# Overlapping the start of the top MLP with the last chunk of the interaction layers: weight rounding, feature loads and the final sums reordered across the engines, with some constants renamed

A Trainium2 kernel in raw Bass, reviewed for correctness before it was run.

## The reference

~~~python
import numpy as np
import jax
import jax.numpy as jnp
def _softmax(x, axis=-1):
    return jax.nn.softmax(x, axis=axis)
def _gelu(x):
    return jax.nn.gelu(x, approximate=True)
def _silu(x):
    return jax.nn.silu(x)
def _sigmoid(x):
    return jax.nn.sigmoid(x)
def _layernorm(x, axis=-1, eps=1e-05):
    m = jnp.mean(x, axis=axis, keepdims=True)
    v = jnp.var(x, axis=axis, keepdims=True)
    return (x - m) / jnp.sqrt(v + eps)
def _scatter_add(tgt, idx, src, axis=0):
    return tgt.at[idx].add(src)
def _segment_sum(src, seg, n):
    return jax.ops.segment_sum(src, seg, n)
kernel_name = 'mk_dlrm_tower_d1_rec_r8_4e9ac8'
def setup_inputs(seed: int=0):
    np.random.seed(seed)
    _w = jnp.asarray
    def _rec_inputs():
        import jax
        import jax.numpy as jnp
        _tk = jax.random.key(seed)
        dense_ctx = jax.random.normal(jax.random.fold_in(_tk, 190), (2048, 16), jnp.float32)
        ids = jnp.stack([jax.random.randint(jax.random.fold_in(_tk, 200 + f), (2048,), 0, v, jnp.int32) for f, v in enumerate([1250, 1250, 12500, 1250, 125000, 1000, 1250, 1250, 125000, 1250, 1250, 1250, 1000, 1250, 1250, 12500, 1000, 12500, 1250, 12500, 1250, 1250, 12500, 1250, 12500, 125000, 12500, 125000, 125000, 1000, 12500, 1250, 1000, 1250, 125000, 12500, 1000, 1250, 1250])], axis=1)
        tbl_0 = 0.05 * jax.random.normal(jax.random.fold_in(_tk, 500 + 0), (1250, 16), jnp.float32)
        tbl_1 = 0.05 * jax.random.normal(jax.random.fold_in(_tk, 500 + 1), (1250, 16), jnp.float32)
        tbl_2 = 0.05 * jax.random.normal(jax.random.fold_in(_tk, 500 + 2), (12500, 16), jnp.float32)
        tbl_3 = 0.05 * jax.random.normal(jax.random.fold_in(_tk, 500 + 3), (1250, 16), jnp.float32)
        tbl_4 = 0.05 * jax.random.normal(jax.random.fold_in(_tk, 500 + 4), (125000, 16), jnp.float32)
        tbl_5 = 0.05 * jax.random.normal(jax.random.fold_in(_tk, 500 + 5), (1000, 16), jnp.float32)
        tbl_6 = 0.05 * jax.random.normal(jax.random.fold_in(_tk, 500 + 6), (1250, 16), jnp.float32)
        tbl_7 = 0.05 * jax.random.normal(jax.random.fold_in(_tk, 500 + 7), (1250, 16), jnp.float32)
        tbl_8 = 0.05 * jax.random.normal(jax.random.fold_in(_tk, 500 + 8), (125000, 16), jnp.float32)
        tbl_9 = 0.05 * jax.random.normal(jax.random.fold_in(_tk, 500 + 9), (1250, 16), jnp.float32)
        tbl_10 = 0.05 * jax.random.normal(jax.random.fold_in(_tk, 500 + 10), (1250, 16), jnp.float32)
        tbl_11 = 0.05 * jax.random.normal(jax.random.fold_in(_tk, 500 + 11), (1250, 16), jnp.float32)
        tbl_12 = 0.05 * jax.random.normal(jax.random.fold_in(_tk, 500 + 12), (1000, 16), jnp.float32)
        tbl_13 = 0.05 * jax.random.normal(jax.random.fold_in(_tk, 500 + 13), (1250, 16), jnp.float32)
        tbl_14 = 0.05 * jax.random.normal(jax.random.fold_in(_tk, 500 + 14), (1250, 16), jnp.float32)
        tbl_15 = 0.05 * jax.random.normal(jax.random.fold_in(_tk, 500 + 15), (12500, 16), jnp.float32)
        tbl_16 = 0.05 * jax.random.normal(jax.random.fold_in(_tk, 500 + 16), (1000, 16), jnp.float32)
        tbl_17 = 0.05 * jax.random.normal(jax.random.fold_in(_tk, 500 + 17), (12500, 16), jnp.float32)
        tbl_18 = 0.05 * jax.random.normal(jax.random.fold_in(_tk, 500 + 18), (1250, 16), jnp.float32)
        tbl_19 = 0.05 * jax.random.normal(jax.random.fold_in(_tk, 500 + 19), (12500, 16), jnp.float32)
        tbl_20 = 0.05 * jax.random.normal(jax.random.fold_in(_tk, 500 + 20), (1250, 16), jnp.float32)
        tbl_21 = 0.05 * jax.random.normal(jax.random.fold_in(_tk, 500 + 21), (1250, 16), jnp.float32)
        tbl_22 = 0.05 * jax.random.normal(jax.random.fold_in(_tk, 500 + 22), (12500, 16), jnp.float32)
        tbl_23 = 0.05 * jax.random.normal(jax.random.fold_in(_tk, 500 + 23), (1250, 16), jnp.float32)
        tbl_24 = 0.05 * jax.random.normal(jax.random.fold_in(_tk, 500 + 24), (12500, 16), jnp.float32)
        tbl_25 = 0.05 * jax.random.normal(jax.random.fold_in(_tk, 500 + 25), (125000, 16), jnp.float32)
        tbl_26 = 0.05 * jax.random.normal(jax.random.fold_in(_tk, 500 + 26), (12500, 16), jnp.float32)
        tbl_27 = 0.05 * jax.random.normal(jax.random.fold_in(_tk, 500 + 27), (125000, 16), jnp.float32)
        tbl_28 = 0.05 * jax.random.normal(jax.random.fold_in(_tk, 500 + 28), (125000, 16), jnp.float32)
        tbl_29 = 0.05 * jax.random.normal(jax.random.fold_in(_tk, 500 + 29), (1000, 16), jnp.float32)
        tbl_30 = 0.05 * jax.random.normal(jax.random.fold_in(_tk, 500 + 30), (12500, 16), jnp.float32)
        tbl_31 = 0.05 * jax.random.normal(jax.random.fold_in(_tk, 500 + 31), (1250, 16), jnp.float32)
        tbl_32 = 0.05 * jax.random.normal(jax.random.fold_in(_tk, 500 + 32), (1000, 16), jnp.float32)
        tbl_33 = 0.05 * jax.random.normal(jax.random.fold_in(_tk, 500 + 33), (1250, 16), jnp.float32)
        tbl_34 = 0.05 * jax.random.normal(jax.random.fold_in(_tk, 500 + 34), (125000, 16), jnp.float32)
        tbl_35 = 0.05 * jax.random.normal(jax.random.fold_in(_tk, 500 + 35), (12500, 16), jnp.float32)
        tbl_36 = 0.05 * jax.random.normal(jax.random.fold_in(_tk, 500 + 36), (1000, 16), jnp.float32)
        tbl_37 = 0.05 * jax.random.normal(jax.random.fold_in(_tk, 500 + 37), (1250, 16), jnp.float32)
        tbl_38 = 0.05 * jax.random.normal(jax.random.fold_in(_tk, 500 + 38), (1250, 16), jnp.float32)
        _rk = jax.random.fold_in(_tk, 7)
        W_top1 = 0.0606339 * jax.random.normal(jax.random.fold_in(_tk, 801), (272, 512), jnp.float32)
        W_top2 = 0.0441942 * jax.random.normal(jax.random.fold_in(_tk, 802), (512, 256), jnp.float32)
        W_top3 = 0.0625 * jax.random.normal(jax.random.fold_in(_tk, 803), (256, 1), jnp.float32)
        b_top1 = jnp.zeros((512,), jnp.float32)
        b_top2 = jnp.zeros((256,), jnp.float32)
        return (dense_ctx, ids, tbl_0, tbl_1, tbl_2, tbl_3, tbl_4, tbl_5, tbl_6, tbl_7, tbl_8, tbl_9, tbl_10, tbl_11, tbl_12, tbl_13, tbl_14, tbl_15, tbl_16, tbl_17, tbl_18, tbl_19, tbl_20, tbl_21, tbl_22, tbl_23, tbl_24, tbl_25, tbl_26, tbl_27, tbl_28, tbl_29, tbl_30, tbl_31, tbl_32, tbl_33, tbl_34, tbl_35, tbl_36, tbl_37, tbl_38, W_top1, b_top1, W_top2, b_top2, W_top3)
    dense_ctx, ids, tbl_0, tbl_1, tbl_2, tbl_3, tbl_4, tbl_5, tbl_6, tbl_7, tbl_8, tbl_9, tbl_10, tbl_11, tbl_12, tbl_13, tbl_14, tbl_15, tbl_16, tbl_17, tbl_18, tbl_19, tbl_20, tbl_21, tbl_22, tbl_23, tbl_24, tbl_25, tbl_26, tbl_27, tbl_28, tbl_29, tbl_30, tbl_31, tbl_32, tbl_33, tbl_34, tbl_35, tbl_36, tbl_37, tbl_38, W_top1, b_top1, W_top2, b_top2, W_top3 = _rec_inputs()
    def _L0_rec_setup():
        import jax, jax.numpy as jnp
        import numpy as np
        B, F0, D = (256, 39, 16)
        LAYER_SIZES = [128, 128, 128]
        key = jax.random.key(seed)
        ks = jax.random.split(key, 1 + 2 * len(LAYER_SIZES))
        inputs = jax.random.normal(ks[0], (B, F0, D), dtype=jnp.float32)
        out = {'inputs': inputs}
        field_nums = [F0]
        for i, size in enumerate(LAYER_SIZES):
            fk = field_nums[-1]
            fan_in = F0 * fk
            scale = np.sqrt(2.0 / (fan_in + size)).astype(np.float32)
            out[f'w{i}'] = jax.random.normal(ks[1 + 2 * i], (F0, fk, size), dtype=jnp.float32) * scale
            out[f'b{i}'] = jnp.zeros((size,), dtype=jnp.float32)
            field_nums.append(size // 2)
        return out
    _L0_rec_all = _L0_rec_setup()
    _L0_rec_in = {k: v for k, v in _L0_rec_all.items() if k in ('w0', 'w1', 'w2', 'b0', 'b1', 'b2')}
    del _L0_rec_all
    return {'dense_ctx': dense_ctx, 'ids': ids, 'tbl_0': tbl_0, 'tbl_1': tbl_1, 'tbl_2': tbl_2, 'tbl_3': tbl_3, 'tbl_4': tbl_4, 'tbl_5': tbl_5, 'tbl_6': tbl_6, 'tbl_7': tbl_7, 'tbl_8': tbl_8, 'tbl_9': tbl_9, 'tbl_10': tbl_10, 'tbl_11': tbl_11, 'tbl_12': tbl_12, 'tbl_13': tbl_13, 'tbl_14': tbl_14, 'tbl_15': tbl_15, 'tbl_16': tbl_16, 'tbl_17': tbl_17, 'tbl_18': tbl_18, 'tbl_19': tbl_19, 'tbl_20': tbl_20, 'tbl_21': tbl_21, 'tbl_22': tbl_22, 'tbl_23': tbl_23, 'tbl_24': tbl_24, 'tbl_25': tbl_25, 'tbl_26': tbl_26, 'tbl_27': tbl_27, 'tbl_28': tbl_28, 'tbl_29': tbl_29, 'tbl_30': tbl_30, 'tbl_31': tbl_31, 'tbl_32': tbl_32, 'tbl_33': tbl_33, 'tbl_34': tbl_34, 'tbl_35': tbl_35, 'tbl_36': tbl_36, 'tbl_37': tbl_37, 'tbl_38': tbl_38, 'W_top1': W_top1, 'b_top1': b_top1, 'W_top2': W_top2, 'b_top2': b_top2, 'W_top3': W_top3, 'L0_rec_w0': _L0_rec_in['w0'], 'L0_rec_w1': _L0_rec_in['w1'], 'L0_rec_w2': _L0_rec_in['w2'], 'L0_rec_b0': _L0_rec_in['b0'], 'L0_rec_b1': _L0_rec_in['b1'], 'L0_rec_b2': _L0_rec_in['b2']}
def reference(dense_ctx, ids, tbl_0, tbl_1, tbl_2, tbl_3, tbl_4, tbl_5, tbl_6, tbl_7, tbl_8, tbl_9, tbl_10, tbl_11, tbl_12, tbl_13, tbl_14, tbl_15, tbl_16, tbl_17, tbl_18, tbl_19, tbl_20, tbl_21, tbl_22, tbl_23, tbl_24, tbl_25, tbl_26, tbl_27, tbl_28, tbl_29, tbl_30, tbl_31, tbl_32, tbl_33, tbl_34, tbl_35, tbl_36, tbl_37, tbl_38, W_top1, b_top1, W_top2, b_top2, W_top3, L0_rec_w0, L0_rec_w1, L0_rec_w2, L0_rec_b0, L0_rec_b1, L0_rec_b2):
    import jax
    import jax.numpy as jnp
    def _L0_rec_ref(inputs, w0, w1, w2, b0, b1, b2):
        import jax, jax.numpy as jnp
        import numpy as np
        B, F0, D = (256, 39, 16)
        LAYER_SIZES = [128, 128, 128]
        x0 = inputs
        xk = inputs
        params = [(w0, b0), (w1, b1), (w2, b2)]
        n_layers = len(params)
        direct = []
        for idx, (W, b) in enumerate(params):
            z = jnp.einsum('bhd,bkd,hks->bsd', x0, xk, W) + b[None, :, None]
            z = jax.nn.relu(z)
            if idx != n_layers - 1:
                half = z.shape[1] // 2
                xk = z[:, :half, :]
                direct.append(z[:, half:, :])
            else:
                direct.append(z)
        logit = jnp.sum(jnp.concatenate(direct, axis=1), axis=-1)
        return logit
    e = jnp.stack([tbl_0[ids[:, 0]], tbl_1[ids[:, 1]], tbl_2[ids[:, 2]], tbl_3[ids[:, 3]], tbl_4[ids[:, 4]], tbl_5[ids[:, 5]], tbl_6[ids[:, 6]], tbl_7[ids[:, 7]], tbl_8[ids[:, 8]], tbl_9[ids[:, 9]], tbl_10[ids[:, 10]], tbl_11[ids[:, 11]], tbl_12[ids[:, 12]], tbl_13[ids[:, 13]], tbl_14[ids[:, 14]], tbl_15[ids[:, 15]], tbl_16[ids[:, 16]], tbl_17[ids[:, 17]], tbl_18[ids[:, 18]], tbl_19[ids[:, 19]], tbl_20[ids[:, 20]], tbl_21[ids[:, 21]], tbl_22[ids[:, 22]], tbl_23[ids[:, 23]], tbl_24[ids[:, 24]], tbl_25[ids[:, 25]], tbl_26[ids[:, 26]], tbl_27[ids[:, 27]], tbl_28[ids[:, 28]], tbl_29[ids[:, 29]], tbl_30[ids[:, 30]], tbl_31[ids[:, 31]], tbl_32[ids[:, 32]], tbl_33[ids[:, 33]], tbl_34[ids[:, 34]], tbl_35[ids[:, 35]], tbl_36[ids[:, 36]], tbl_37[ids[:, 37]], tbl_38[ids[:, 38]]], axis=1)
    z = _L0_rec_ref(e, L0_rec_w0, L0_rec_w1, L0_rec_w2, L0_rec_b0, L0_rec_b1, L0_rec_b2)
    z = z.reshape(z.shape[0], -1)
    h = jnp.concatenate([z, dense_ctx], axis=1)
    h = jnp.maximum(h @ W_top1 + b_top1, 0.0)
    h = jnp.maximum(h @ W_top2 + b_top2, 0.0)
    y = h @ W_top3
    return y
_drawn_inputs = setup_inputs
def setup_inputs(seed=0):
    import zlib
    import numpy as np
    out = dict(_drawn_inputs(seed))
    spreads = {'b_top1': (0.0, 2.0),
     'b_top2': (0.0, 2.0),
     'L0_rec_b0': (0.0, 0.339),
     'L0_rec_b1': (0.0, 0.527),
     'L0_rec_b2': (0.0, 0.8)}
    factors = {'tbl_0': 8.0,
     'tbl_1': 8.0,
     'tbl_2': 8.0,
     'tbl_3': 8.0,
     'tbl_4': 8.0,
     'tbl_5': 8.0,
     'tbl_6': 8.0,
     'tbl_7': 8.0,
     'tbl_8': 8.0,
     'tbl_9': 8.0,
     'tbl_10': 8.0,
     'tbl_11': 8.0,
     'tbl_12': 8.0,
     'tbl_13': 8.0,
     'tbl_14': 8.0,
     'tbl_15': 8.0,
     'tbl_16': 8.0,
     'tbl_17': 8.0,
     'tbl_18': 8.0,
     'tbl_19': 8.0,
     'tbl_20': 8.0,
     'tbl_21': 8.0,
     'tbl_22': 8.0,
     'tbl_23': 8.0,
     'tbl_24': 8.0,
     'tbl_25': 8.0,
     'tbl_26': 8.0,
     'tbl_27': 8.0,
     'tbl_28': 8.0,
     'tbl_29': 8.0,
     'tbl_30': 8.0,
     'tbl_31': 8.0,
     'tbl_32': 8.0,
     'tbl_33': 8.0,
     'tbl_34': 8.0,
     'tbl_35': 8.0,
     'tbl_36': 8.0,
     'tbl_37': 8.0,
     'tbl_38': 8.0,
     'L0_rec_w0': 8.0,
     'L0_rec_w1': 6.25,
     'L0_rec_w2': 4.662,
     'dense_ctx': 8.0}
    for name, (base, spread) in spreads.items():
        noise = np.random.default_rng([zlib.crc32(name.encode()), seed]).standard_normal(out[name].shape)
        drawn = base * np.exp(spread * noise) if base else spread * noise
        out[name] = jnp.asarray(drawn.astype(out[name].dtype))
    for name, factor in factors.items():
        out[name] = (out[name] * factor).astype(out[name].dtype)
    return out
~~~

## The kernel before

This version passed the check below.

~~~python
from contextlib import ExitStack
import concourse.bass as bass
import concourse.mybir as mybir
import numpy as np
B, F, D = 2048, 39, 16
S, H = 128, 64
N = B * D
CB = 32
CN = CB * D
CHUNKS = B // CB
FG = 128 // CB
GATHERS = -(-F // FG)
LAST_FG = F - (FG - 1) * GATHERS
SHIFTS = (F + 1) // 2
JT = 3
T0 = -(-SHIFTS // JT)
LAST0 = (SHIFTS - JT * (T0 - 1)) * F
XROWS = F + SHIFTS - 1
TK = -(-F // 2)
G0, GK = -(-T0 // 2), TK // 2
PAIR = 2
STORES = -(-F // GATHERS) + -(-(XROWS - F) // GATHERS)
WHOLE, BY_POOL, BY_DVE = "whole", "low parts by GpSimd", "low parts by VectorE"
KINDS = {
    0: [BY_POOL, BY_DVE, BY_POOL, WHOLE],
    1: [WHOLE, BY_POOL, WHOLE, BY_DVE, BY_POOL, WHOLE, BY_POOL, BY_DVE, BY_POOL, WHOLE],
}
KINDS[2] = KINDS[1]
WHOLE_SLOTS, POOL_SLOTS, SPLIT_SLOTS = 3, 2, 5
AFTER, OUT2, XA, OUT0 = 9, 5, 4, 5
T1, T2 = 512, 256
CTX = 16
MB = 512
MSTEPS = B // MB
STAGED = {0: 0, 1: T0, 2: T0 + TK}
TURNED = T0 + 2 * TK
ALL_TILES = TURNED + T0
class Group:
    def __init__(self, stage, chunk, g, counts):
        total = T0 if stage == 0 else TK
        self.stage, self.chunk, self.g, self.kind = stage, chunk, g, KINDS[stage][g]
        self.tiles = range(PAIR * g, min(PAIR * (g + 1), total))
        self.ends_layer = self.tiles[-1] == total - 1
        self.rows = 128 if stage else (LAST0 if self.ends_layer else JT * F)
        self.split = self.kind != WHOLE
        self.n = counts["all"]
        self.k = counts["split"]
        self.of_kind = counts[self.kind]
        counts["all"] += 1
        counts["split"] += self.split
        counts[self.kind] += 1
        self.slot = self.of_kind % {WHOLE: WHOLE_SLOTS, BY_POOL: POOL_SLOTS, BY_DVE: 1}[self.kind]
        self.split_slot = self.k % SPLIT_SLOTS
def plan():
    counts = dict.fromkeys(("all", "split", WHOLE, BY_POOL, BY_DVE), 0)
    order = [(0, 0)]
    for c in range(CHUNKS):
        order += [(1, c)] + [(0, c + 1)] * (c + 1 < CHUNKS) + [(2, c)]
    return {(stage, c): [Group(stage, c, g, counts) for g in range(len(KINDS[stage]))]
            for stage, c in order}
PLAN = plan()
EVERY = [g for gs in PLAN.values() for g in gs]
SPLITS = [g for g in EVERY if g.split]
WHOLES = [g for g in EVERY if not g.split]
LIKE = 2
PER = {"all": sum(map(len, KINDS.values())),
       "split": sum(k != WHOLE for ks in KINDS.values() for k in ks),
       BY_POOL: sum(k == BY_POOL for ks in KINDS.values() for k in ks),
       BY_DVE: sum(k == BY_DVE for ks in KINDS.values() for k in ks)}
assert (PER["all"] - PER["split"]) % WHOLE_SLOTS == 0
assert PER[BY_POOL] % POOL_SLOTS == 0 and PER["split"] % SPLIT_SLOTS == 0
WHOLE_TILE, SPLIT_TILE = {}, {}
for _stage in range(3):
    for _group in PLAN[_stage, 0]:
        for _t in _group.tiles:
            _to = SPLIT_TILE if _group.split else WHOLE_TILE
            _to[_stage, _t] = len(_to)
def tower(nc, table, ids, row_base, ctx_t, staged, wt1, wt1c, wt2, cols, out):
    f32, f32r, i32 = mybir.dt.float32, mybir.dt.float32r, mybir.dt.int32
    ALU, ACT, AX = mybir.AluOpType, mybir.ActivationFunctionType, mybir.AxisListType
    x0_dram = nc.dram_tensor("x0_rows", (XROWS, N), f32, kind="Internal").ap()
    feats_dram = nc.dram_tensor("feats_all", (128, 2, B), f32, kind="Internal").ap()
    with ExitStack() as stack:
        def sb(name, shape, dt=f32):
            return stack.enter_context(nc.sbuf_tensor(name, shape, dt))
        def bank(name, banks=1):
            return stack.enter_context(nc.psum_tensor(name, [128, banks * 512], f32))
        def sem(name):
            return stack.enter_context(nc.semaphore(name))
        w_whole = sb("w_whole", [128, len(WHOLE_TILE), S])
        w_high = sb("w_high", [128, len(SPLIT_TILE), S], f32r)
        w_low = sb("w_low", [128, len(SPLIT_TILE), S], f32r)
        cols_sb = sb("cols_sb", [128, 3 + T1 // 128 + 2 * (T2 // 128)])
        bias = [cols_sb[:, i:i + 1] for i in range(3)]
        bt1 = [cols_sb[:, 3 + i:4 + i] for i in range(4)]
        bt2 = [cols_sb[:, 7 + i:8 + i] for i in range(2)]
        wt3 = [cols_sb[:, 9 + i:10 + i] for i in range(2)]
        row_base_sb = sb("row_base_sb", [128, GATHERS], i32)
        ids_sb = [sb(f"ids{i}", [128, GATHERS], i32) for i in range(2)]
        index = [sb(f"index{i}", [128, GATHERS], i32) for i in range(2)]
        rows_sb = [sb(f"rows{i}", [128, GATHERS * D]) for i in range(2)]
        xh = [sb(f"xh{i}", [128, TK, CN]) for i in range(2)]
        xa = sb("xa", [JT * F, CN])
        xb = sb("xb", [JT * F, T0, CN])
        prod_whole = sb("prod_whole", [128, WHOLE_SLOTS, PAIR, CN])
        prod_pool = sb("prod_pool", [128, POOL_SLOTS, PAIR, CN])
        high = sb("high", [128, SPLIT_SLOTS, PAIR, CN], f32r)
        low = sb("low", [128, SPLIT_SLOTS, PAIR, CN], f32r)
        direct = sb("direct", [128, CN])
        last = sb("last", [128, CN])
        chunk_feats = [sb(f"chunk_feats{i}", [128, 2, CB]) for i in range(2)]
        stage_sb = xh[1][:, :, :].rearrange("p t n -> p (t n)")[:, 0:ALL_TILES * S].rearrange(
            "p (t s) -> p t s", s=S)
        flat = xh[0][:, :, :].rearrange("p t n -> p (t n)")
        n1, n2 = T1 // 128, T2 // 128
        wt1_sb = flat[:, 0:2 * T1].rearrange("p (i n) -> p i n", n=T1)
        wt2_sb = flat[:, 1024:1024 + n1 * T2].rearrange("p (i n) -> p i n", n=T2)
        wt1c_sb = flat[0:CTX, 2048:2048 + T1]
        ctx_sb = flat[0:CTX, 2560:2560 + B]
        feats = flat[:, 4608:4608 + 2 * B].rearrange("p (i b) -> p i b", b=B)
        h1 = xh[1][:, 0:n1, :]
        h2 = xh[1][:, n1:n1 + n2, :]
        y_sb = xh[1][0:1, 8:8 + MSTEPS, :]
        mlp_weights = [("wt1", wt1_sb), ("wt1c", wt1c_sb), ("wt2", wt2_sb)]
        def mlp_inputs(m):
            at = slice(m * MB, (m + 1) * MB)
            return [("feats", feats[:, :, at]), ("ctx", ctx_sb[:, at])]
        def split_places(weights, products):
            w = weights[:, :, :].rearrange("p t s -> p (t s)")
            x = products[:, :, :, :].rearrange("p s i n -> p (s i) n")
            return {"wt1": w[:, 0:2 * T1].rearrange("p (i n) -> p i n", n=T1),
                    "wt1c": w[0:CTX, 2 * T1:3 * T1],
                    "wt2": w[:, 3 * T1:3 * T1 + n1 * T2].rearrange("p (i n) -> p i n", n=T2),
                    "feats": [x[:, 0:2, :], x[:, 3:5, :]],
                    "ctx": [x[0:CTX, 2, :], x[0:CTX, 5, :]],
                    "h1": x[:, 6:6 + n1, :]}
        hi, lo = split_places(w_high, high), split_places(w_low, low)
        z = [bank(f"z{i}") for i in range(3)]
        xk = [bank("x1"), bank("x2")]
        xa_ps = bank("xa_ps")
        prod_dve = bank("prod_dve", PAIR)
        prod_dve_v = prod_dve[:, :].rearrange("p (i n) -> p i n", n=CN)
        z_h1 = [prod_dve[:, 0:512], prod_dve[:, 512:1024], xk[0][:, :], xk[1][:, :]]
        z_h2 = [z[0][:, :], z[1][:, :]]
        z_y = z[2][0:1, :]
        staged_loaded = [sem(f"staged{i}_loaded") for i in range(3)]
        cols_loaded = sem("cols_loaded")
        mlp_loaded = sem("mlp_loaded")
        w0_summed = sem("w0_summed")
        w_rounded = sem("w_rounded")
        w_ready = sem("w_ready")
        pads_cleared = sem("pads_cleared")
        ids_loaded = [sem(f"ids_loaded{i}") for i in range(2)]
        base_loaded = sem("base_loaded")
        index_ready = sem("index_ready")
        gather_begun = sem("gather_begun")
        gathered = [sem(f"gathered{i}") for i in range(2)]
        stored = [sem(f"stored{i}") for i in range(2)]
        xh_loaded = [sem(f"xh_loaded{i}") for i in range(2)]
        x0_loaded = sem("x0_loaded")
        xa_copied = sem("xa_copied")
        products_ready = sem("products_ready")
        high_ready = sem("high_ready")
        low_by_pool = sem("low_by_pool")
        low_by_dve = sem("low_by_dve")
        products_used = sem("products_used")
        relu_done = [sem(f"relu{i}_done") for i in range(3)]
        direct_summed = sem("direct_summed")
        feats_stored = [sem(f"feats_stored{i}") for i in range(2)]
        feats_loaded = [sem(f"feats_loaded{i}") for i in range(MSTEPS)]
        last_summed = sem("last_summed")
        mlp_high = sem("mlp_high")
        mlp_low = sem("mlp_low")
        inputs_high = sem("inputs_high")
        inputs_low = sem("inputs_low")
        hidden1_done = sem("hidden1_done")
        hidden1_relu = sem("hidden1_relu")
        hidden1_high = sem("hidden1_high")
        hidden1_low = sem("hidden1_low")
        hidden2_done = sem("hidden2_done")
        hidden2_relu = sem("hidden2_relu")
        y_done = sem("y_done")
        y_copied = sem("y_copied")
        y_stored = sem("y_stored")
        def groups(stage, c):
            return PLAN[stage, c if isinstance(c, int) else LIKE + (stage == 0)]
        def count(c, group, value, per):
            if isinstance(c, int):
                return value
            return (c - group.chunk) * PER[per] + value
        def wait_count(engine, semaphore, c, group, value, per):
            if value > 0:
                engine.wait_ge(semaphore, count(c, group, value, per))
        def wait_made(engine, stage, c):
            group = groups(stage, c)[-1]
            wait_count(engine, products_ready, c, group, group.n + 1, "all")
        def over_chunks(engine, step, tail=2):
            step(0, 0)
            step(1, 1)
            with engine.Fori(1, (CHUNKS - tail) // 2) as i:
                step(2 * i, 0)
                step(2 * i + 1, 1)
            for c in range(CHUNKS - tail, CHUNKS):
                step(c, c % 2)
        firsts = [g for stage in range(3) for g in PLAN[stage, 0]]
        N_GROUPS, N_SPLIT = len(firsts), sum(g.split for g in firsts)
        def weight_tiles(g):
            n = len(g.tiles)
            to = (SPLIT_TILE if g.split else WHOLE_TILE)[g.stage, g.tiles[0]]
            at = STAGED[g.stage] + g.tiles[0]
            return slice(to, to + n), stage_sb[:, at:at + n, :]
        block = stack.enter_context(nc.Block())
        @block.sync
        def _(sp):
            def load_ids(c, p):
                sp.dma_start(ids_sb[p][:, :], ids[bass.ds(c * 128, 128), :]).then_inc(ids_loaded[p], 16)
            def store_rows(c, p):
                sp.wait_ge(gathered[p], 8 * GATHERS * (c - p) + 16 * GATHERS)
                col = x0_dram[:, bass.ds(c * CN, CN)]
                for again in range(2):
                    for g in range(FG):
                        f0 = g * GATHERS
                        n = min(GATHERS, (XROWS - F if again else F) - f0)
                        if n > 0:
                            src = rows_sb[p][g * CB:(g + 1) * CB, 0:n * D]
                            dst = col[again * F + f0:again * F + f0 + n, :]
                            sp.dma_start(dst.rearrange("f (b d) -> b f d", d=D),
                                         src.rearrange("b (f d) -> b f d", d=D)
                                         ).then_inc(stored[p], 16)
            def load_pairs(c):
                col = x0_dram[:, bass.ds(c * CN, CN)]
                for jj in range(JT):
                    n = (SHIFTS - jj + JT - 1) // JT
                    at = slice(jj * F, (jj + 1) * F)
                    sp.dma_start(xa[at, :], col[0:F, :]).then_inc(x0_loaded, 16)
                    step = col.ap[0][0]
                    shifted = bass.AP(tensor=col.tensor, offset=col.offset + jj * step,
                                      ap=[[step, F], [JT * step, n], [1, CN]])
                    sp.dma_start(xb[at, 0:n, :], shifted).then_inc(x0_loaded, 16)
            def load_fields(c, p):
                col = x0_dram[:, bass.ds(c * CN, CN)]
                step = col.ap[0][0]
                for hh in range(2):
                    n = (F + 1 - hh) // 2
                    spread = bass.AP(tensor=col.tensor, offset=col.offset + hh * step,
                                     ap=[[0, H], [2 * step, n], [1, CN]])
                    sp.dma_start(xh[p][hh * H:(hh + 1) * H, 0:n, :], spread).then_inc(xh_loaded[p], 16)
            def store_feats(c, p):
                sp.wait_ge(direct_summed, c + 1)
                sp.wait_ge(last_summed, c + 1)
                sp.dma_start(feats_dram[:, :, bass.ds(c * CB, CB)],
                             chunk_feats[p][:, :, :]).then_inc(feats_stored[p], 16)
            def chunk(c, p):
                known = isinstance(c, int)
                store_rows(c, p)
                if not known or c + 2 < CHUNKS:
                    sp.wait_ge(index_ready, c + 1)
                    load_ids(c + 2, p)
                sp.wait_ge(stored[p], 8 * STORES * (c - p) + 16 * STORES)
                if not known or c >= 1:
                    wait_made(sp, 0, c - 1)
                load_pairs(c)
                if not known or c >= 2:
                    wait_made(sp, 2, c - 2)
                elif c == 1:
                    sp.wait_ge(pads_cleared, 2)
                load_fields(c, p)
                if not known or c >= 2:
                    store_feats(c - 2, p)
            load_ids(0, 0)
            sp.dma_start(row_base_sb[:, :], row_base).then_inc(base_loaded, 16)
            load_ids(1, 1)
            for i, (at, n) in enumerate([(0, T0), (TURNED, T0), (T0, TK), (T0 + TK, TK)]):
                sp.dma_start(stage_sb[:, at:at + n, :], staged[:, at:at + n, :]
                             ).then_inc(staged_loaded[max(i - 1, 0)], 16)
            sp.dma_start(cols_sb[:, :], cols).then_inc(cols_loaded, 16)
            over_chunks(sp, chunk)
            wait_made(sp, 2, CHUNKS - 2)
            for dst, src in ((wt1_sb, wt1), (wt2_sb, wt2), (wt1c_sb, wt1c), (ctx_sb, ctx_t)):
                sp.dma_start(dst, src).then_inc(mlp_loaded, 16)
            for c in range(CHUNKS - 2, CHUNKS):
                store_feats(c, c % 2)
            for p in range(2):
                sp.wait_ge(feats_stored[p], 16 * CHUNKS // 2)
            for m in range(MSTEPS):
                at = slice(m * MB, (m + 1) * MB)
                sp.dma_start(feats[:, :, at], feats_dram[:, :, at]).then_inc(feats_loaded[m], 16)
            sp.wait_ge(y_copied, MSTEPS)
            sp.dma_start(out.rearrange("(m b) o -> o m b", b=MB), y_sb).then_inc(y_stored, 16)
            sp.wait_ge(y_stored, 16)
        @block.gpsimd
        def _(pool):
            def begin_gather(c, p):
                pool.wait_ge(ids_loaded[p], 8 * (c - p) + 16)
                pool.tensor_tensor(index[p][:, :], ids_sb[p][:, :], row_base_sb[:, :],
                                   ALU.add).then_inc(index_ready, 1)
                if not isinstance(c, int) or c >= 2:
                    pool.wait_ge(stored[p], 8 * STORES * (c - p))
                pool.wait_ge(index_ready, c + 1)
                pool.sem_inc(gather_begun, 1)
            def gather(p, j):
                n = CB * (FG if j < LAST_FG else FG - 1)
                pool.indirect_dma_start(
                    rows_sb[p][0:n, j * D:(j + 1) * D], None, table,
                    bass.IndirectOffsetOnAxis(ap=index[p][0:n, j:j + 1], axis=0),
                ).then_inc(gathered[p], 16)
            def chunk(c, p):
                known = isinstance(c, int)
                gathers = [(c + 3, 1 - p)] if not known or c + 3 < CHUNKS else []
                if known and c == 0:
                    gathers.insert(0, (2, 0))
                left = [(at, q, j) for at, q in gathers for j in range(GATHERS)]
                stages = [(1, c), (0, c + 1), (2, c)]
                if known and c == CHUNKS - 1:
                    stages.pop(1)
                mine = [(g, at) for s, at in stages for g in groups(s, at) if g.kind == BY_POOL]
                for i, (g, at) in enumerate(mine):
                    low_parts(g, at)
                    for _ in range(-(-len(left) // (len(mine) - i))):
                        at, q, j = left.pop(0)
                        if j == 0:
                            begin_gather(at, q)
                        gather(q, j)
            def low_parts(g, c):
                wait_count(pool, high_ready, c, g, g.k + 1, "split")
                n = len(g.tiles)
                pool.tensor_tensor(
                    low[0:g.rows, g.split_slot, 0:n, :], prod_pool[0:g.rows, g.slot, 0:n, :],
                    high[0:g.rows, g.split_slot, 0:n, :].bitcast(f32), ALU.subtract,
                ).then_inc(low_by_pool, 1)
            pool.memset(xh[0][H:128, TK - 1, :], 0.0).then_inc(pads_cleared, 1)
            pool.wait_ge(pads_cleared, 1)
            pool.wait_ge(base_loaded, 16)
            for c in range(2):
                begin_gather(c, c)
                for j in range(GATHERS):
                    gather(c, j)
            pool.wait_ge(w_ready, N_SPLIT)
            pool.wait_ge(w_rounded, N_GROUPS)
            pool.memset(xh[1][H:128, TK - 1, :], 0.0).then_inc(pads_cleared, 1)
            pool.wait_ge(pads_cleared, 2)
            for g in groups(0, 0):
                if g.kind == BY_POOL:
                    low_parts(g, 0)
            over_chunks(pool, chunk, tail=4)
        @block.vector
        def _(dve):
            def low_parts(g, c):
                wait_count(dve, high_ready, c, g, g.k + 1, "split")
                n = len(g.tiles)
                dve.tensor_tensor(
                    low[0:g.rows, g.split_slot, 0:n, :], prod_dve_v[0:g.rows, 0:n, :],
                    high[0:g.rows, g.split_slot, 0:n, :].bitcast(f32), ALU.subtract,
                ).then_inc(low_by_dve, 1)
            def products(stage, c, spread, shared, after=None):
                owed = None
                for g in groups(stage, c):
                    if g.kind == WHOLE:
                        into = prod_whole[:, g.slot, :, :]
                        if g.of_kind >= WHOLE_SLOTS:
                            wait_count(dve, products_used, c, g,
                                       WHOLES[g.of_kind - WHOLE_SLOTS].n + 1, "all")
                    elif g.kind == BY_POOL:
                        into = prod_pool[:, g.slot, :, :]
                        wait_count(dve, low_by_pool, c, g, g.of_kind - POOL_SLOTS + 1, BY_POOL)
                    else:
                        into = prod_dve_v
                        wait_count(dve, low_by_dve, c, g, g.of_kind, BY_DVE)
                    n = len(g.tiles)
                    t = slice(g.tiles[0], g.tiles[0] + n)
                    dve.tensor_tensor(
                        into[0:g.rows, 0:n, :], spread[0:g.rows, t, :],
                        shared[0:g.rows, :].unsqueeze(1).broadcast_to([g.rows, n, CN]), ALU.mult,
                    ).then_inc(products_ready, 1)
                    if owed:
                        low_parts(owed, c)
                    owed = g if g.kind == BY_DVE else None
                    if g.g == AFTER and after:
                        after()
                assert not owed
            def sum_over_d(into, src, done):
                dve.tensor_reduce(into, src[:, :].rearrange("p (b d) -> p b d", d=D),
                                  axis=AX.X, op=ALU.add).then_inc(done, 1)
            def sum_last(c, p):
                dve.wait_ge(relu_done[2], c + 1)
                sum_over_d(chunk_feats[p][:, 1, :], last, last_summed)
            def sum_direct(c, p):
                dve.wait_ge(relu_done[1], 3 * c + 3)
                if not isinstance(c, int) or c >= 2:
                    dve.wait_ge(feats_stored[p], 8 * (c - p))
                sum_over_d(chunk_feats[p][:, 0, :], direct, direct_summed)
            def copy_y(m):
                dve.wait_ge(y_done, m + 1)
                dve.tensor_copy(y_sb[:, m, :], z_y).then_inc(y_copied, 1)
            def layer0(c):
                dve.wait_ge(x0_loaded, (c + 1) * 2 * JT * 16)
                dve.wait_ge(xa_copied, c + 1)
                products(0, c, xb, xa_ps)
            def chunk(c, p):
                dve.wait_ge(xh_loaded[p], 16 * (c - p) + 32)
                dve.wait_ge(relu_done[0], 3 * c + 2)
                begun = isinstance(c, int) and c == 0
                products(1, c, xh[p], xk[0], None if begun else lambda: sum_last(c - 1, 1 - p))
                if not (isinstance(c, int) and c == CHUNKS - 1):
                    layer0(c + 1)
                dve.wait_ge(relu_done[1], 3 * c + 2)
                products(2, c, xh[p], xk[1], lambda: sum_direct(c, p))
            dve.wait_ge(staged_loaded[0], 32)
            dve.tensor_tensor(stage_sb[:, 0:T0, :], stage_sb[:, 0:T0, :],
                              stage_sb[:, TURNED:TURNED + T0, :], ALU.add).then_inc(w0_summed, 1)
            for i, g in enumerate(firsts):
                if g.split:
                    to, src = weight_tiles(g)
                    dve.wait_ge(w_rounded, i + 1)
                    dve.tensor_tensor(w_low[:, to, :], src, w_high[:, to, :].bitcast(f32),
                                      ALU.subtract).then_inc(w_ready, 1)
            dve.wait_ge(pads_cleared, 1)
            layer0(0)
            over_chunks(dve, chunk)
            sum_last(CHUNKS - 1, 1)
            for i, (name, src) in enumerate(mlp_weights):
                dve.wait_ge(mlp_high, i + 1)
                dve.tensor_tensor(lo[name], src, hi[name].bitcast(f32),
                                  ALU.subtract).then_inc(mlp_low, 1)
            def inputs_low_parts(m):
                for i, (name, src) in enumerate(mlp_inputs(m)):
                    dve.wait_ge(inputs_high, 2 * m + i + 1)
                    dve.tensor_tensor(lo[name][m % 2], src, hi[name][m % 2].bitcast(f32),
                                      ALU.subtract).then_inc(inputs_low, 1)
            inputs_low_parts(0)
            for m in range(MSTEPS):
                if m + 1 < MSTEPS:
                    inputs_low_parts(m + 1)
                for j in range(n1):
                    dve.wait_ge(hidden1_relu, n1 * m + j + 1)
                    if m:
                        dve.wait_ge(hidden2_done, n2 * m)
                    dve.tensor_copy(hi["h1"][:, j, :], h1[:, j, :]).then_inc(hidden1_high, 1)
                    dve.wait_ge(hidden1_high, n1 * m + j + 1)
                    dve.tensor_tensor(lo["h1"][:, j, :], h1[:, j, :], hi["h1"][:, j, :].bitcast(f32),
                                      ALU.subtract).then_inc(hidden1_low, 1)
                if m:
                    copy_y(m - 1)
            copy_y(MSTEPS - 1)
        @block.tensor
        def _(pe):
            def contract(stage, c):
                if not (isinstance(c, int) and c == 0):
                    pe.wait_ge(relu_done[stage], (1 if stage == 2 else 3) * c)
                for g in groups(stage, c):
                    def mm(weights, table, src, i, is_last=False):
                        t = g.tiles[i]
                        return pe.matmul(
                            z[stage][:, :], weights[0:g.rows, table[stage, t], :],
                            src[0:g.rows, i, :], start=t == 0 and weights is not w_low and src is not lows,
                            stop=g.ends_layer and is_last)
                    every = range(len(g.tiles))
                    lows = None
                    if g.kind == WHOLE:
                        wait_count(pe, products_ready, c, g, g.n + 1, "all")
                        src = prod_whole[:, g.slot, :, :]
                        for i in every:
                            done = mm(w_whole, WHOLE_TILE, src, i, i == every[-1])
                    else:
                        wait_count(pe, high_ready, c, g, g.k + 1, "split")
                        highs = high[:, g.split_slot, :, :]
                        lows = low[:, g.split_slot, :, :]
                        for i in every:
                            mm(w_high, SPLIT_TILE, highs, i)
                            mm(w_low, SPLIT_TILE, highs, i)
                        made = low_by_pool if g.kind == BY_POOL else low_by_dve
                        wait_count(pe, made, c, g, g.of_kind + 1, g.kind)
                        for i in every:
                            done = mm(w_high, SPLIT_TILE, lows, i, i == every[-1])
                    done.then_inc(products_used, 1)
            def chunk(c, p):
                contract(1, c)
                if not (isinstance(c, int) and c == CHUNKS - 1):
                    contract(0, c + 1)
                contract(2, c)
            pe.wait_ge(w_ready, sum(g.split for g in PLAN[0, 0]))
            pe.wait_ge(w_rounded, G0)
            contract(0, 0)
            pe.wait_ge(w_ready, N_SPLIT)
            pe.wait_ge(w_rounded, N_GROUPS)
            over_chunks(pe, chunk)
            def third_layer(m):
                pe.wait_ge(hidden2_relu, n2 * (m + 1))
                if m:
                    pe.wait_ge(y_copied, m)
                for i in range(n2):
                    mm = pe.matmul(z_y, wt3[i], h2[:, i, :], start=i == 0, stop=i == n2 - 1)
                mm.then_inc(y_done, 1)
            pe.wait_ge(cols_loaded, 16)
            pe.wait_ge(mlp_high, len(mlp_weights))
            pe.wait_ge(mlp_low, len(mlp_weights))
            for m in range(MSTEPS):
                pe.wait_ge(inputs_high, 2 * (m + 1))
                pe.wait_ge(inputs_low, 2 * (m + 1))
                for j in range(n1):
                    if m:
                        pe.wait_ge(hidden1_relu, n1 * (m - 1) + j + 1)
                    js = slice(j * 128, (j + 1) * 128)
                    ks = [((hi["wt1"][:, i, js], lo["wt1"][:, i, js]),
                           (hi["feats"][m % 2][:, i, :], lo["feats"][m % 2][:, i, :]))
                          for i in range(2)]
                    ks.append(((hi["wt1c"][:, js], lo["wt1c"][:, js]),
                               (hi["ctx"][m % 2], lo["ctx"][m % 2])))
                    for i, ((wh, wl), (xhi, xlo)) in enumerate(ks):
                        pe.matmul(z_h1[j], wh, xhi, start=i == 0, stop=False)
                        pe.matmul(z_h1[j], wl, xhi, start=False, stop=False)
                        mm = pe.matmul(z_h1[j], wh, xlo, start=False, stop=i == 2)
                    mm.then_inc(hidden1_done, 1)
                if m:
                    third_layer(m - 1)
                    pe.wait_ge(hidden2_relu, n2 * m)
                for part in range(2):
                    for i in range(n1):
                        pe.wait_ge((hidden1_high, hidden1_low)[part], n1 * m + i + 1)
                        for j in range(n2):
                            js = slice(j * 128, (j + 1) * 128)
                            if part == 0:
                                pe.matmul(z_h2[j], hi["wt2"][:, i, js], hi["h1"][:, i, :],
                                          start=i == 0, stop=False)
                                pe.matmul(z_h2[j], lo["wt2"][:, i, js], hi["h1"][:, i, :],
                                          start=False, stop=False)
                            else:
                                mm = pe.matmul(z_h2[j], hi["wt2"][:, i, js], lo["h1"][:, i, :],
                                               start=False, stop=i == n1 - 1)
                                if i == n1 - 1:
                                    mm.then_inc(hidden2_done, 1)
            third_layer(MSTEPS - 1)
        @block.scalar
        def _(act):
            def layer_out(stage, c):
                end = groups(stage, c)[-1]
                wait_count(act, products_used, c, end, end.n + 1, "all")
                begun = isinstance(c, int) and c == 0
                if stage == 2:
                    if not begun:
                        act.wait_ge(last_summed, c)
                    act.activation(last[:, :], z[2][:, :], ACT.Relu,
                                   bias=bias[2]).then_inc(relu_done[2], 1)
                    return
                if not begun:
                    wait_made(act, stage + 1, c - 1)
                feed = slice(0, H) if stage == 0 else slice(H, 128)
                leave = slice(H, 128) if stage == 0 else slice(0, H)
                for half in (slice(0, H), slice(H, 128)):
                    act.activation(xk[stage][half, :], z[stage][feed, :], ACT.Relu,
                                   bias=bias[stage][feed, :]).then_inc(relu_done[stage], 1)
                if stage == 0 and not begun:
                    act.wait_ge(direct_summed, c)
                act.activation(direct[leave, :], z[stage][leave, :], ACT.Relu,
                               bias=bias[stage][leave, :]).then_inc(relu_done[stage], 1)
            def copy_xa(c):
                act.wait_ge(x0_loaded, (c + 1) * 2 * JT * 16)
                if not (isinstance(c, int) and c == 0):
                    wait_made(act, 0, c - 1)
                act.activation(xa_ps[0:JT * F, :], xa[:, :], ACT.Copy).then_inc(xa_copied, 1)
            def round_group(g, c):
                wait_count(act, products_ready, c, g, g.n + 1, "all")
                if g.k >= SPLIT_SLOTS:
                    wait_count(act, products_used, c, g, SPLITS[g.k - SPLIT_SLOTS].n + 1, "all")
                n = len(g.tiles)
                src = prod_pool[:, g.slot, :, :] if g.kind == BY_POOL else prod_dve_v
                act.activation(high[0:g.rows, g.split_slot, 0:n, :], src[0:g.rows, 0:n, :],
                               ACT.Copy).then_inc(high_ready, 1)
            def round_stage(stage, c, between=()):
                between = dict(between)
                for i, g in enumerate(g for g in groups(stage, c) if g.split):
                    round_group(g, c)
                    if i in between:
                        between[i]()
            def chunk(c, p):
                final = isinstance(c, int) and c == CHUNKS - 1
                begun = isinstance(c, int) and c == 0
                during1 = {}
                if not begun:
                    during1[OUT2] = lambda: layer_out(2, c - 1)
                if not final:
                    during1[XA] = lambda: copy_xa(c + 1)
                round_stage(1, c, during1)
                if not final:
                    round_stage(0, c + 1)
                layer_out(1, c)
                round_stage(2, c, {} if final else {OUT0: lambda: layer_out(0, c + 1)})
            act.wait_ge(w0_summed, 1)
            for g in firsts:
                if g.g == 0 and g.stage:
                    act.wait_ge(staged_loaded[g.stage], 16)
                to, src = weight_tiles(g)
                act.activation((w_high if g.split else w_whole)[:, to, :], src,
                               ACT.Copy).then_inc(w_rounded, 1)
            act.wait_ge(cols_loaded, 16)
            copy_xa(0)
            round_stage(0, 0)
            layer_out(0, 0)
            over_chunks(act, chunk)
            layer_out(2, CHUNKS - 1)
            act.wait_ge(products_used, len(EVERY))
            act.wait_ge(mlp_loaded, 64)
            for name, src in mlp_weights:
                act.activation(hi[name], src, ACT.Copy).then_inc(mlp_high, 1)
            def round_inputs(m):
                act.wait_ge(feats_loaded[m], 16)
                if m >= 2:
                    act.wait_ge(hidden1_done, n1 * (m - 1))
                for name, src in mlp_inputs(m):
                    act.activation(hi[name][m % 2], src, ACT.Copy).then_inc(inputs_high, 1)
            def second_out(m):
                for j in range(n2):
                    act.wait_ge(hidden2_done, n2 * m + j + 1)
                    if m and j == 0:
                        act.wait_ge(y_done, m)
                    act.activation(h2[:, j, :], z_h2[j], ACT.Relu,
                                   bias=bt2[j]).then_inc(hidden2_relu, 1)
            round_inputs(0)
            for m in range(MSTEPS):
                if m + 1 < MSTEPS:
                    round_inputs(m + 1)
                for j in range(n1):
                    act.wait_ge(hidden1_done, n1 * m + j + 1)
                    if m:
                        act.wait_ge(hidden1_low, n1 * (m - 1) + j + 1)
                    act.activation(h1[:, j, :], z_h1[j], ACT.Relu,
                                   bias=bt1[j]).then_inc(hidden1_relu, 1)
                second_out(m)
def kernel(**inputs):
    import concourse.bacc as bacc
    from concourse.bass_utils import run_bass_kernel_spmd
    a = {k: np.ascontiguousarray(np.asarray(v)) for k, v in inputs.items()}
    w0 = a["L0_rec_w0"]
    w0a = np.zeros((128, T0, S), w0.dtype)
    w0b = np.zeros((128, T0, S), w0.dtype)
    first = np.arange(F)
    for j in range(SHIFTS):
        second = (first + j) % F
        at = slice(j % JT * F, (j % JT + 1) * F)
        w0a[at, j // JT] = w0[first, second]
        if j:
            w0b[at, j // JT] = w0[second, first]
    def by_fields(w):
        tiles = np.zeros((2 * TK, H, w.shape[2]), w.dtype)
        tiles[:F] = w
        return np.ascontiguousarray(tiles.reshape(TK, 2 * H, w.shape[2]).transpose(1, 0, 2))
    def by_128(m):
        return np.ascontiguousarray(m.reshape(-1, 128, m.shape[1]).transpose(1, 0, 2))
    turned = np.r_[H:S, 0:H]
    wt1 = a["W_top1"]
    cols = np.concatenate(
        [a["L0_rec_b0"].reshape(1, S), a["L0_rec_b1"][turned].reshape(1, S),
         a["L0_rec_b2"].reshape(1, S), a["b_top1"].reshape(-1, 128), a["b_top2"].reshape(-1, 128),
         a["W_top3"].reshape(-1, 128)]).T
    ids = np.zeros((CHUNKS, CB, FG * GATHERS), a["ids"].dtype)
    ids[:, :, :F] = a["ids"].reshape(CHUNKS, CB, F)
    ids = ids.reshape(CHUNKS, CB, FG, GATHERS).transpose(0, 2, 1, 3).reshape(CHUNKS * 128, GATHERS)
    tables = [a[f"tbl_{f}"] for f in range(F)]
    begins = np.zeros(FG * GATHERS, a["ids"].dtype)
    begins[:F] = np.cumsum([0] + [len(t) for t in tables[:-1]])
    row_base = np.repeat(begins.reshape(FG, GATHERS), CB, axis=0)
    arrays = {
        "table": np.concatenate(tables),
        "ids": np.ascontiguousarray(ids),
        "row_base": row_base,
        "ctx_t": np.ascontiguousarray(a["dense_ctx"].T),
        "staged": np.concatenate([w0a, by_fields(a["L0_rec_w1"][:, :, turned]),
                                  by_fields(a["L0_rec_w2"]), w0b], axis=1),
        "wt1": by_128(np.concatenate([wt1[H:2 * H], wt1[0:H], wt1[2 * H:4 * H]])),
        "wt1c": np.ascontiguousarray(wt1[4 * H:]),
        "wt2": by_128(a["W_top2"]),
        "cols": np.ascontiguousarray(cols),
    }
    nc = bacc.Bacc("TRN2", target_bir_lowering=False, num_devices=1)
    dram = {k: nc.dram_tensor(k, v.shape, mybir.dt.from_np(v.dtype), kind="ExternalInput").ap()
            for k, v in arrays.items()}
    out = nc.dram_tensor("out", (B, 1), mybir.dt.float32, kind="ExternalOutput").ap()
    tower(nc, *dram.values(), out)
    r = run_bass_kernel_spmd(nc, [arrays], core_ids=[0])
    return r.results[0]["out"]
~~~

## The change

The change starts the top MLP before the last chunk has drained. ScalarE rounds the first MLP layer's weights as soon as the last stage-1 contraction is done, into split-weight tiles that only stages 0 and 1 used. The sync engine loads the first three feature blocks without waiting for the last two chunks' features. VectorE prepares the first layer's low parts before the last sum, and the second layer's weights are made ready while the first layer runs.

~~~diff
--- before.py
+++ after.py
@@ -16,19 +16,19 @@
 T0 = -(-SHIFTS // JT)
 LAST0 = (SHIFTS - JT * (T0 - 1)) * F
 XROWS = F + SHIFTS - 1
 TK = -(-F // 2)
-G0, GK = -(-T0 // 2), TK // 2
 PAIR = 2
+G0, GK = -(-T0 // PAIR), TK // PAIR
 STORES = -(-F // GATHERS) + -(-(XROWS - F) // GATHERS)
 WHOLE, BY_POOL, BY_DVE = "whole", "low parts by GpSimd", "low parts by VectorE"
 KINDS = {
     0: [BY_POOL, BY_DVE, BY_POOL, WHOLE],
     1: [WHOLE, BY_POOL, WHOLE, BY_DVE, BY_POOL, WHOLE, BY_POOL, BY_DVE, BY_POOL, WHOLE],
 }
 KINDS[2] = KINDS[1]
 WHOLE_SLOTS, POOL_SLOTS, SPLIT_SLOTS = 3, 2, 5
-AFTER, OUT2, XA, OUT0 = 9, 5, 4, 5
+SUM_AFTER, LAST_OUT_AFTER, XA_AFTER, FIRST_OUT_AFTER = 9, 5, 4, 5
 T1, T2 = 512, 256
 CTX = 16
 MB = 512
 MSTEPS = B // MB
@@ -121,8 +121,9 @@
         h1 = xh[1][:, 0:n1, :]
         h2 = xh[1][:, n1:n1 + n2, :]
         y_sb = xh[1][0:1, 8:8 + MSTEPS, :]
         mlp_weights = [("wt1", wt1_sb), ("wt1c", wt1c_sb), ("wt2", wt2_sb)]
+        FIRST_LAYER = 2
         def mlp_inputs(m):
             at = slice(m * MB, (m + 1) * MB)
             return [("feats", feats[:, :, at]), ("ctx", ctx_sb[:, at])]
         def split_places(weights, products):
@@ -133,8 +134,9 @@
                     "wt2": w[:, 3 * T1:3 * T1 + n1 * T2].rearrange("p (i n) -> p i n", n=T2),
                     "feats": [x[:, 0:2, :], x[:, 3:5, :]],
                     "ctx": [x[0:CTX, 2, :], x[0:CTX, 5, :]],
                     "h1": x[:, 6:6 + n1, :]}
+        assert 3 * T1 <= S * sum(stage < 2 for stage, _ in SPLIT_TILE)
         hi, lo = split_places(w_high, high), split_places(w_low, low)
         z = [bank(f"z{i}") for i in range(3)]
         xk = [bank("x1"), bank("x2")]
         xa_ps = bank("xa_ps")
@@ -277,13 +279,14 @@
             over_chunks(sp, chunk)
             wait_made(sp, 2, CHUNKS - 2)
             for dst, src in ((wt1_sb, wt1), (wt2_sb, wt2), (wt1c_sb, wt1c), (ctx_sb, ctx_t)):
                 sp.dma_start(dst, src).then_inc(mlp_loaded, 16)
-            for c in range(CHUNKS - 2, CHUNKS):
-                store_feats(c, c % 2)
-            for p in range(2):
-                sp.wait_ge(feats_stored[p], 16 * CHUNKS // 2)
             for m in range(MSTEPS):
+                if m == MSTEPS - 1:
+                    for c in range(CHUNKS - 2, CHUNKS):
+                        store_feats(c, c % 2)
+                for p in range(2):
+                    sp.wait_ge(feats_stored[p], 16 * (m + 1) * (MB // CB) // 2)
                 at = slice(m * MB, (m + 1) * MB)
                 sp.dma_start(feats[:, :, at], feats_dram[:, :, at]).then_inc(feats_loaded[m], 16)
             sp.wait_ge(y_copied, MSTEPS)
             sp.dma_start(out.rearrange("(m b) o -> o m b", b=MB), y_sb).then_inc(y_stored, 16)
@@ -374,9 +377,9 @@
                     ).then_inc(products_ready, 1)
                     if owed:
                         low_parts(owed, c)
                     owed = g if g.kind == BY_DVE else None
-                    if g.g == AFTER and after:
+                    if g.g == SUM_AFTER and after:
                         after()
                 assert not owed
             def sum_over_d(into, src, done):
                 dve.tensor_reduce(into, src[:, :].rearrange("p (b d) -> p b d", d=D),
@@ -416,19 +419,23 @@
                                       ALU.subtract).then_inc(w_ready, 1)
             dve.wait_ge(pads_cleared, 1)
             layer0(0)
             over_chunks(dve, chunk)
-            sum_last(CHUNKS - 1, 1)
-            for i, (name, src) in enumerate(mlp_weights):
+            def mlp_low_part(i):
+                name, src = mlp_weights[i]
                 dve.wait_ge(mlp_high, i + 1)
                 dve.tensor_tensor(lo[name], src, hi[name].bitcast(f32),
                                   ALU.subtract).then_inc(mlp_low, 1)
             def inputs_low_parts(m):
                 for i, (name, src) in enumerate(mlp_inputs(m)):
                     dve.wait_ge(inputs_high, 2 * m + i + 1)
                     dve.tensor_tensor(lo[name][m % 2], src, hi[name][m % 2].bitcast(f32),
                                       ALU.subtract).then_inc(inputs_low, 1)
+            for i in range(FIRST_LAYER):
+                mlp_low_part(i)
             inputs_low_parts(0)
+            sum_last(CHUNKS - 1, 1)
+            mlp_low_part(FIRST_LAYER)
             for m in range(MSTEPS):
                 if m + 1 < MSTEPS:
                     inputs_low_parts(m + 1)
                 for j in range(n1):
@@ -491,10 +498,10 @@
                 for i in range(n2):
                     mm = pe.matmul(z_y, wt3[i], h2[:, i, :], start=i == 0, stop=i == n2 - 1)
                 mm.then_inc(y_done, 1)
             pe.wait_ge(cols_loaded, 16)
-            pe.wait_ge(mlp_high, len(mlp_weights))
-            pe.wait_ge(mlp_low, len(mlp_weights))
+            pe.wait_ge(mlp_high, FIRST_LAYER)
+            pe.wait_ge(mlp_low, FIRST_LAYER)
             for m in range(MSTEPS):
                 pe.wait_ge(inputs_high, 2 * (m + 1))
                 pe.wait_ge(inputs_low, 2 * (m + 1))
                 for j in range(n1):
@@ -513,8 +520,11 @@
                     mm.then_inc(hidden1_done, 1)
                 if m:
                     third_layer(m - 1)
                     pe.wait_ge(hidden2_relu, n2 * m)
+                else:
+                    pe.wait_ge(mlp_high, len(mlp_weights))
+                    pe.wait_ge(mlp_low, len(mlp_weights))
                 for part in range(2):
                     for i in range(n1):
                         pe.wait_ge((hidden1_high, hidden1_low)[part], n1 * m + i + 1)
                         for j in range(n2):
@@ -571,21 +581,28 @@
                 for i, g in enumerate(g for g in groups(stage, c) if g.split):
                     round_group(g, c)
                     if i in between:
                         between[i]()
+            def round_mlp(i):
+                name, src = mlp_weights[i]
+                act.activation(hi[name], src, ACT.Copy).then_inc(mlp_high, 1)
             def chunk(c, p):
                 final = isinstance(c, int) and c == CHUNKS - 1
                 begun = isinstance(c, int) and c == 0
                 during1 = {}
                 if not begun:
-                    during1[OUT2] = lambda: layer_out(2, c - 1)
+                    during1[LAST_OUT_AFTER] = lambda: layer_out(2, c - 1)
                 if not final:
-                    during1[XA] = lambda: copy_xa(c + 1)
+                    during1[XA_AFTER] = lambda: copy_xa(c + 1)
                 round_stage(1, c, during1)
                 if not final:
                     round_stage(0, c + 1)
                 layer_out(1, c)
-                round_stage(2, c, {} if final else {OUT0: lambda: layer_out(0, c + 1)})
+                if final:
+                    act.wait_ge(mlp_loaded, 64)
+                    for i in range(FIRST_LAYER):
+                        round_mlp(i)
+                round_stage(2, c, {} if final else {FIRST_OUT_AFTER: lambda: layer_out(0, c + 1)})
             act.wait_ge(w0_summed, 1)
             for g in firsts:
                 if g.g == 0 and g.stage:
                     act.wait_ge(staged_loaded[g.stage], 16)
@@ -597,12 +614,8 @@
             round_stage(0, 0)
             layer_out(0, 0)
             over_chunks(act, chunk)
             layer_out(2, CHUNKS - 1)
-            act.wait_ge(products_used, len(EVERY))
-            act.wait_ge(mlp_loaded, 64)
-            for name, src in mlp_weights:
-                act.activation(hi[name], src, ACT.Copy).then_inc(mlp_high, 1)
             def round_inputs(m):
                 act.wait_ge(feats_loaded[m], 16)
                 if m >= 2:
                     act.wait_ge(hidden1_done, n1 * (m - 1))
@@ -614,9 +627,11 @@
                     if m and j == 0:
                         act.wait_ge(y_done, m)
                     act.activation(h2[:, j, :], z_h2[j], ACT.Relu,
                                    bias=bt2[j]).then_inc(hidden2_relu, 1)
+            act.wait_ge(products_used, len(EVERY))
             round_inputs(0)
+            round_mlp(FIRST_LAYER)
             for m in range(MSTEPS):
                 if m + 1 < MSTEPS:
                     round_inputs(m + 1)
                 for j in range(n1):
~~~

## The check

The check is the build for the chip, then a run in the instruction-level simulator with its race detector on. The run must end, and the outputs must be finite and agree with the reference within bounds. The ways it can end:

A. it passes
B. a data race: two accesses to the same memory (SBUF, PSUM or DRAM) that nothing orders, a PSUM bank conflict among them
C. a semaphore race: a wait that different increments can meet, or an increment or clear that is not ordered with a wait and can change what the wait sees
D. deadlock or hang: instructions wait on each other for ever, whether the build finds the cycle, the simulator stops, or the run times out
E. NaN or inf turns up in an output or on the way
F. wrong values: finite, but they differ from the reference by more than the check allows
G. a read of memory that was never written or still holds another tile's data, or an access out of bounds
H. the build refuses the kernel: no space, an operand or instruction that the hardware rules do not allow, or a check of the builder such as low-precision accumulation
I. the chip stops the program with an error

## The review, before the run

**Early overwrite of `w_high` / `w_low` (highest risk).** `SPLIT_TILE` holds 6 tiles for stage 0, 12 for stage 1 and 12 for stage 2, numbered 0–5, 6–17 and 18–29.
- `wt1` covers columns 0–1023 (tiles 0–7) and `wt1c` covers 1024–1535 (tiles 8–11). Both stay below tile 18, and the new assert reads 1536 <= 2304.
- `wt2` covers tiles 12–19, which touches stage 2. It stays behind `act.wait_ge(products_used, len(EVERY))`.
- The early `round_mlp(0)` and `round_mlp(1)` follow `layer_out(1, c)` for chunk 63, which waits for `products_used >= 1526`. By then PE has finished stage 1 of chunk 63, and stage 0 of chunk 63 came before it.
- VectorE writes `w_low` only after `mlp_high`, so it inherits that order. PE's concurrent stage-2 reads use tiles 18–29.

**Feature loads against stores.** The wait is `16 * (m + 1) * (MB // CB) // 2`, that is 128, 256, 384 and 512 per parity. Block m needs 8(m+1) stores of each parity, so the counts match.
- This semaphore spans many DMAs, and the Trainium skill's DMA page warns that a later DMA's partial increments can satisfy a wait meant for an earlier one.
- Here stores of one parity are chained: `sum_direct` waits `feats_stored[p] >= 8 * (c - p)` before the data of the next store exists.
- When block 0 is loaded, 480 is already certain on both parities, because SP has waited for `direct_summed >= 62`. Only stores 60 and 61 can be in flight, in columns 1920–1983. Blocks 0–2 end at column 1535.
- Block 3 waits for 512, after `store_feats(62)` and `store_feats(63)`.

**`xh[0]` reuse.** The MLP weights and `feats` (columns 4608–8703) land after `wait_made(sp, 2, CHUNKS - 2)`, the last read of `xh[0]` by the interaction layers. Chunk 63 uses `xh[1]`.

**Deadlock.**
- ScalarE now waits `mlp_loaded >= 64` inside chunk 63, before `round_stage(2, c)`. Those loads need only VectorE's stage-2 products of chunk 62 and SP's chunk 63 step. Neither needs later ScalarE work.
- VectorE's `inputs_low_parts(0)` now precedes `sum_last(63)`. It needs `round_inputs(0)`, which needs `layer_out(2, 63)`, all of `products_used` and `feats_loaded[0]`.
- `layer_out(2, 63)` waits for `last_summed >= 63`, made by `sum_last(62)` inside chunk 63. SP loads block 0 before it waits for `last_summed` of chunks 62 or 63. There is no cycle.
- Block 3 needs `last_summed >= 64`, which VectorE gives before its MLP loop.

**PE and PSUM.** PE starts with `mlp_high >= 2` and `mlp_low >= 2`, then waits for 3 at m = 0 before the second layer.
- Both counters total three increments, in the order 0, 1, 2.
- `z_h1` reuses `prod_dve` and the `xk` banks. PE has already waited for the last `products_ready`, `high_ready` and `low_by_dve`, so VectorE and ScalarE are finished there.
- `z[2]` is read by `layer_out(2, 63)` before `inputs_high` rises. During the first layer's matmuls `sum_last(63)` and `round_mlp(2)` touch SBUF only.

**`high` / `low` as MLP buffers.** `round_inputs(0)` follows all of `products_used`, so the PE, GpSimd and VectorE readers are done. The `m % 2` slots are guarded as before.

**`chunk_feats[1]` and `last`.** `sum_direct(63)` has waited for 496, so store 61 is finished before `sum_last(63)` writes. Nothing rewrites `last` afterwards.

**Names and numerics.** All four renamed constants are updated at their uses. `G0` stays 4 and now follows `PAIR`. The rounding and subtraction are unchanged, and every source is loaded before it is read.

Least trust goes to the early `feats_stored` waits, since a later store may still be raising the same semaphore. The chain through `sum_direct` makes each threshold certain beforehand.

A 89%, B 4%, C 3%, D 2%, E 0.3%, F 0.7%, G 0.4%, H 0.4%, I 0.2%.

Forecast: A.

## The result

The version passed the check.

## Which parts matter

Each of these was run through the same check:

- the change without its part at lines 430 to 517 (from `inputs_low_parts(0)`) of the kernel before: deadlocked ("DeadlockException: Deadlock detected! / simulate(): machine quiescent with 21 timeline(s) still parked — deadlock: /   core 0 I-1484: parked on SemWait { wait: SyncWait { sync_type: semaphore, id: 143, ant_name: Some("hidden1_relu"), wait_mode: sem_ge_imm, wait_value: Some(1), wait_reg: None }, receive_overhead_ns: 7 }")

## Why

The review's forecast, A, matches the result. Five places carry the risk.

**Weights rounded early.** `round_mlp(0)` and `round_mlp(1)` write columns 0–1535 of `w_high`, which are split tiles 0–11.
- Stages 0 and 1 own tiles 0–17 and stage 2 owns 18–29.
- The calls stand after `layer_out(1, c)`, which for chunk 63 waits until `products_used` is 1526. All matmuls through stage 1 of that chunk come before that count, so in what is left of the interaction layers PE reads only tiles 18–29.
- VectorE writes `w_low` behind `dve.wait_ge(mlp_high, i + 1)` and inherits the order.
- `wt2` fills tiles 12–19, so it must wait for stage 2. It does: `layer_out(2, CHUNKS - 1)` already waits for 1536, and `act.wait_ge(products_used, len(EVERY))` repeats that.
- Rounding before `layer_out(1, c)`, or including `wt2`, could have overwritten live tiles (not run).

**Feature blocks loaded early.** The wait `16 * (m + 1) * (MB // CB) // 2` gives 128, 256, 384 and 512 per parity.
- SP reaches block 0 after seeing `direct_summed` at 62.
- `sum_direct(60)` and `sum_direct(61)` each waited for 480 on their own parity, so the first three thresholds were met beforehand.
- Only stores 60 and 61 can still be in flight, in columns 1920–1983. Blocks 0–2 end at column 1535.
- Block 3 waits for all 512, after both last stores.

**The final sum and the stores, moved together.** On VectorE, `inputs_low_parts(0)` stands before `sum_last(CHUNKS - 1, 1)`.
- It waits for `inputs_high`. ScalarE raises that after `feats_loaded[0]`, which SP's block 0 load raises.
- SP issues that load before `store_feats(63)`, whose wait needs `last_summed` at 64. The chain ends there.
- Had the stores stayed ahead of the loads, SP would wait for the sum, VectorE for ScalarE, and ScalarE for SP (not run).

**ScalarE's new wait for `mlp_loaded`.** It stands before `round_stage(2, c)` of chunk 63.
- SP issues those loads after its chunk 63 step and after VectorE's stage-2 products of chunk 62.
- Neither needs any ScalarE work later than this wait.

**`mlp_high` and `mlp_low`.** Each is raised three times, in the order 0, 1, 2.
- PE needs two before the first layer.
- It needs three at `m == 0` before the second layer, in the new `else` branch.

**What the run with a part left out shows.** Restoring lines 430 to 517 loses the calls after `inputs_low_parts(0)`: `sum_last(CHUNKS - 1, 1)` and `mlp_low_part(FIRST_LAYER)`. PE's old waits for all three weights return ahead of its loop.
- `mlp_low` then never reaches 3, so PE parks before its first MLP matmul.
- ScalarE, in its MLP loop, parks on `hidden1_done`, which only those matmuls raise.
- VectorE, in its own loop at m = 0, j = 0, parks on `hidden1_relu` at 1, which ScalarE raises after that wait. This agrees with the printed message. PE's wait for the same value is at m = 1, which it cannot reach.
- SP would also lack the last `last_summed`.

So this hang comes from missing increments and does not test the order of the calls. The printed range does not settle whether the loop over `FIRST_LAYER` was left out too; `mlp_low` stays below 3 either way.

The evidence does not settle whether the overlap saves time. The tile boundary, the store thresholds and the absence of a cycle rest on reading and on the pass as a whole.

## On a chip

The pass gives no chip time and no chip values, so the gain from the overlap and the chip's float32r rounding are open; nothing shown covers either. The Trainium skill's "DMA: Bandwidth & Descriptors" page says that DMAs in flight which share a semaphore can fill each other's count; the code avoids relying on this because 480 is certain on both parities before block 0 is loaded, and block 3 waits for the full total of 512.

## The review in hindsight

The review was right, and the deciding steps were counts. "By then PE has finished stage 1 of chunk 63" closes the early weight write, and "480 is already certain on both parities" closes the shared store semaphore.

The deadlock section also holds. "SP loads block 0 before it waits for `last_summed` of chunks 62 or 63" is what lets the final sum move behind `inputs_low_parts(0)`. The run with a part left out fits its count that both weight counters total three increments: without the third, PE's restored wait for all three never passes.

One real flaw is that two places are ranked first. The weight overwrite is headed "highest risk", while the close gives least trust to the `feats_stored` waits, with a reason for that doubt but none for ranking it above the weights. The review also did not say that `layer_out(2, 63)` already waits for 1536, so the moved `products_used` wait adds no new order.

## What to carry to other kernels

When a loop of waits and increments is split into early and late calls, count the total on each semaphore again: the run with the late calls left out hung because counters could no longer reach their waits. When a buffer is reused early, name the exact tiles and the count that proves their last reader finished. When a wait on a semaphore shared by several DMAs is lowered, show that the threshold was already certain before a later DMA could add to it, as the skill's DMA page warns.
